# Selective state-space cross-attention followed by a top-2 mixture-of-experts layer

A Trainium2 kernel in raw Bass, and a series of changes to it. Each change is traced through the code, then its result is given.

Five engine programs run side by side and are ordered only by the semaphores in the code. The tensor engine does in-projection and convolution together, in one matmul group per batch pair and output half, and computes the x and dt projections; the scalar and vector engines build tanh gates, softplus and layer norms. The state-space part then walks `N2` steps, called states here, per batch pair: the tensor engine broadcasts B rows into banks 2 to 5 and C rows into banks 6 and 7 of `ps`, the scalar engine copies C rows and makes `decay`, the vector engine forms `drive` and scans, the gpsimd engine multiplies by C, and the tensor engine sums the products in banks 0 and 1. After a second norm, router logits choose two experts per token, and every expert's gate, up and down matmuls run with weights and activations split into high and low parts. Buffers such as `c_rows`, `state` and `drive` are reused between phases.

## The inputs

The reference program's inputs, by name, type and shape:

~~~text
x: float32 [4, 256, 256]
ctx_1024: float32 [4, 256, 128]
L0_xattn_in_proj_w: float32 [256, 128]
L0_xattn_conv_w: float32 [256, 4]
L0_xattn_conv_b: float32 [256]
L0_xattn_x_proj_w: float32 [40, 256]
L0_xattn_dt_proj_w: float32 [256, 8]
L0_xattn_dt_proj_b: float32 [256]
L0_xattn_A_log: float32 [256, 16]
L0_xattn_D: float32 [256]
L0_ffn_w_gate: float32 [256, 8]
L0_ffn_w1: float32 [8, 256, 512]
L0_ffn_w3: float32 [8, 256, 512]
L0_ffn_w2: float32 [8, 512, 256]
~~~

## The kernel

This version passes the check below.

~~~python
from contextlib import ExitStack
import concourse.bass as bass
from concourse import mybir
P = 128
ALU = mybir.AluOpType
ACT = mybir.ActivationFunctionType
F32 = mybir.dt.float32
F32R = mybir.dt.float32r
BF16 = mybir.dt.bfloat16
AX_X = mybir.AxisListType.X
EPS = 1e-5
SOFTCAP = 30.0
TOPK = 2
RS = 6
def xattn_ffn(nc, x, ctx_t, in_proj_t, conv_w_t, channel_rows, x_proj_rows, dt_proj_t, w_gate, w1, w3, w2, out):
    DM, B, L = ctx_t.shape
    DI = in_proj_t.shape[1]
    TAPS = conv_w_t.shape[0]
    DR = dt_proj_t.shape[0]
    DS = channel_rows.shape[1] - 3
    E, H, I = w1.shape
    assert DM == P and DI == L == H == 2 * P and DS == 16
    PAD = TAPS - 1
    ET = DI // P
    PAIRS = B // 2
    T = 2 * L
    NT = B * L // P
    N2 = DS // 2
    BCR = 2 * DS
    DT0 = 3 * BCR
    HK = H // P
    IT = I // P
    TG = B * L // T
    TT = T // P
    UE = TG * IT
    UB = 2 * UE
    WCOLS = 2 * HK * I + IT * H
    W3_AT, W2_AT = HK * I, 2 * HK * I
    with ExitStack() as ctx:
        def sb(name, shape, dt=F32):
            return ctx.enter_context(nc.sbuf_tensor(name, shape, dt))
        def sem(name):
            return ctx.enter_context(nc.semaphore(name))
        ctx_pad = sb("ctx_pad", [P, B, L + PAD])
        inw = sb("inw", [P, DI])
        tapw = sb("tapw", [P, TAPS, DI])
        channel = sb("channel", [P, ET, 3 + DS])
        conv_bias, dt_bias, dskip, alog = channel[:, :, 0], channel[:, :, 1], channel[:, :, 2], channel[:, :, 3:]
        half_conv_bias = sb("half_conv_bias", [P, ET])
        xpw = sb("xpw", [P, ET, DT0 + DR])
        dtw = sb("dtw", [P, DI])
        exp_alog = sb("exp_alog", [P, ET, DS])
        neg_a = sb("neg_a", [P, ET, DS])
        diag_d = sb("diag_d", [P, ET, P])
        ident = sb("ident", [P, P])
        ident_bc = sb("ident_bc", [P, BCR], BF16)
        select = sb("select", [P, BCR, P], BF16)
        xs = sb("xs", [P, NT, H])
        wg = sb("wg", [P, HK, E])
        wg_hi = sb("wg_hi", [P, HK, E], F32R)
        wg_lo = sb("wg_lo", [P, HK, E], F32R)
        tanh_t = sb("tanh_t", [P, PAIRS * ET, T])
        u = sb("u", [P, PAIRS * ET, T])
        convw = u[:, 0:2].rearrange("p n (k e) -> p (n k) e", e=DI)
        bc_round = sb("bc_round", [P, T], BF16)
        bc_mid = sb("bc_mid", [P, T], BF16)
        bc = sb("bc", [P, PAIRS, T], BF16)
        dt_lo = sb("dt_lo", [P, PAIRS, T])
        delta = sb("delta", [P, PAIRS * ET, 2, L])
        du = sb("du", [P, PAIRS * ET, T])
        stats = sb("stats", [P, NT, 6])
        mv = sb("mv", [P, NT, 2])
        rstd = sb("rstd", [P, NT])
        inv_var = sb("inv_var", [P, NT])
        half_rstd = sb("half_rstd", [P, NT])
        neg_half_mr = sb("neg_half_mr", [P, NT])
        zt = sb("zt", [P, NT, L])
        decay = sb("decay", [P, ET, 2, 2, L])
        drive = sb("drive", [P, ET, 2, T])
        state = sb("state", [P, ET, 2, T])
        c_rows = sb("c_rows", [P, 2, 2, T])
        prod = sb("prod", [P, ET, 2, T])
        sp_exp, sp_abs, sp_ln = state[:, 0], state[:, 1], drive[:, 0]
        sp_max, sp_round = drive[:, 1, 0], drive[:, 1, 1]
        half_t, bc_rest = c_rows[:, 0, 0], c_rows[:, 0, 1]
        z = prod[:].rearrange("p a b (c l) -> p (a b c) l", l=L)
        yg = tanh_t[:].rearrange("p n (b l) -> p n b l", b=2)
        stats2 = sb("stats2", [P, NT, 6])
        mv2 = sb("mv2", [P, NT, 2])
        rstd2 = sb("rstd2", [P, NT])
        inv_var2 = sb("inv_var2", [P, NT])
        xn = c_rows[:].rearrange("p a b (c h) -> p (a b c) h", h=H)
        xt_hi = sb("xt_hi", [P, HK, B * L], F32R)
        xt_lo = sb("xt_lo", [P, HK, B * L], F32R)
        lg_tanh = sb("lg_tanh", [P, NT, E])
        lg_max = sb("lg_max", [P, NT])
        lg_exp = sb("lg_exp", [P, NT, E])
        lg_sum = sb("lg_sum", [P, NT])
        probs = sb("probs", [P, NT, E + 8 - TOPK])
        top8 = sb("top8", [P, NT, 8])
        chosen = sb("chosen", [P, NT, 8])
        others = sb("others", [P, NT, E + 8 - TOPK])
        weight = sb("weight", [P, NT, E])
        w_raw = sb("w_raw", [P, WCOLS])
        w_hi = sb("w_hi", [P, 2, WCOLS], F32R)
        w_lo = sb("w_lo", [P, 2, WCOLS], F32R)
        g_tanh, g_silu2 = state[:, 0], state[:, 1]
        hid = drive[:, 0]
        hid_hi = sb("hid_hi", [P, 2, T], F32R)
        hid_lo = sb("hid_lo", [P, 2, T], F32R)
        ps = ctx.enter_context(nc.psum_tensor("ps", [P, 8, T], F32))
        s_small = sem("small_landed")
        s_vec = sem("vectors_landed")
        s_ctx = sem("ctx_landed")
        s_x = sem("x_landed")
        s_raw = sem("raw_landed")
        s_inw = sem("in_proj_landed")
        s_out = sem("out_stored")
        s_const = sem("constants_built")
        s_pad = sem("pads_cleared")
        s_tap = sem("tap_weights_ready")
        s_const_v = sem("vector_constants_ready")
        s_alog = sem("exp_alog_ready")
        s_conv = sem("conv_done")
        s_tanh = sem("conv_tanh_done")
        s_half = sem("conv_half_done")
        s_selm = sem("select_ready")
        s_u = sem("u_done")
        s_xp = sem("x_proj_done")
        s_bca = sem("bc_parts_scalar")
        s_bcv = sem("bc_parts_vector")
        s_dtlo = sem("dt_lo_ready")
        s_dt = sem("dt_proj_done")
        s_spa = sem("softplus_scalar_steps")
        s_spv = sem("softplus_vector_steps")
        s_du = sem("du_ready")
        s_ln1 = sem("ln1_steps")
        s_root = sem("variance_root_done")
        s_zt = sem("z_tanh_done")
        s_gz = sem("gated_z_ready")
        s_rows = sem("bc_rows_broadcast")
        s_crow = sem("c_rows_copied")
        s_decay = sem("decay_ready")
        s_drive = sem("drive_ready")
        s_state = sem("state_ready")
        s_prod = sem("prod_ready")
        s_sum = sem("prod_summed")
        s_open = sem("y_opened")
        s_yg = sem("yg_ready")
        s_yt = sem("y_turned")
        s_x1 = sem("x1_ready")
        s_ln2 = sem("ln2_steps")
        s_xn = sem("xn_ready")
        s_xt = sem("xn_turned")
        s_xhi = sem("xt_hi_ready")
        s_xlo = sem("xt_lo_ready")
        s_lg = sem("logits_done")
        s_rta = sem("router_scalar_steps")
        s_rtv = sem("router_vector_steps")
        s_whi = sem("w_hi_ready")
        s_wlo = sem("w_lo_ready")
        s_wg = sem("gate_weights_split")
        s_gate = sem("gate_done")
        s_up = sem("up_done")
        s_gt = sem("gate_tanh_done")
        s_gs = sem("gate_silu_done")
        s_hid = sem("hid_done")
        s_hhi = sem("hid_hi_done")
        s_hlo = sem("hid_lo_done")
        s_down = sem("down_unit_done")
        s_acc = sem("down_added")
        x_rows = x.rearrange("b (t p) h -> p (b t) h", p=P)
        out_rows = out.rearrange("b (t p) h -> p (b t) h", p=P)
        w1_d = w1.rearrange("e (k p) i -> e p k i", p=P)
        w3_d = w3.rearrange("e (k p) i -> e p k i", p=P)
        w2_d = w2.rearrange("e (k p) h -> e p k h", p=P)
        block = ctx.enter_context(nc.Block())
        @block.sync
        def _(sp):
            sp.dma_start(inw[:], in_proj_t).then_inc(s_inw, 16)
            sp.dma_start(convw, conv_w_t.rearrange("(o k) e -> o k e", o=1).to_broadcast((P, TAPS, DI))).then_inc(s_inw, 16)
            for b in range(B):
                sp.dma_start(ctx_pad[:, b, PAD:], ctx_t[:, b]).then_inc(s_ctx, 16)
            sp.dma_start(xpw[:], x_proj_rows.rearrange("(k p) c -> p k c", p=P)).then_inc(s_small, 16)
            sp.dma_start(dtw[DT0:DT0 + DR, :], dt_proj_t).then_inc(s_small, 16)
            sp.dma_start(wg[:], w_gate.rearrange("(k p) e -> p k e", p=P)).then_inc(s_small, 16)
            def load_expert(e):
                for at, w, k in ((0, w1_d, HK), (W3_AT, w3_d, HK), (W2_AT, w2_d, IT)):
                    sp.dma_start(w_raw[:, at:at + WCOLS // 3].rearrange("p (k i) -> p k i", k=k),
                                 w[e].rearrange("o p k i -> (o p) k i")).then_inc(s_raw, 16)
            load_expert(slice(0, 1))
            with sp.Fori(0, E - 1) as e:
                sp.wait_ge(s_whi, IT * e + IT)
                sp.wait_ge(s_wlo, IT * e + IT)
                load_expert(bass.ds(e + 1, 1))
            for g in range(TG):
                sp.wait_ge(s_acc, (E - 1) * TG * TT + (g + 1) * TT)
                sp.dma_start(out_rows[:, g * TT:(g + 1) * TT], xs[:, g * TT:(g + 1) * TT]).then_inc(s_out, 16)
            sp.wait_ge(s_out, 16 * TG)
        def over_state_pairs(engine, p, body):
            body(0)
            with engine.Fori(1, N2 // 2 - 1) as i:
                body(i)
            body(N2 // 2 - 1)
        def over_expert_pairs(engine, body):
            body(0, True, False)
            with engine.Fori(1, E // 2 - 1) as i:
                body(i, False, False)
            body(E // 2 - 1, False, True)
        @block.gpsimd
        def _(pool):
            pool.memset(ctx_pad[:, :, 0:PAD], 0.0).then_inc(s_pad, 1)
            pool.memset(ident_bc[:], 0.0).then_inc(s_pad, 1)
            pool.memset(ident[:], 0.0).then_inc(s_pad, 1)
            pool.wait_ge(s_pad, 2)
            for copy in range(3):
                pool.affine_select(out=ident_bc[:], in_=ident_bc[:], compare_op=ALU.not_equal, fill=1.0,
                                   base=-copy * BCR, pattern=[[-1, BCR]], channel_multiplier=1).then_inc(s_const, 1)
                pool.wait_ge(s_const, copy + 1)
            pool.wait_ge(s_pad, 3)
            pool.affine_select(out=ident[:], in_=ident[:], compare_op=ALU.not_equal, fill=1.0, base=0,
                               pattern=[[-1, P]], channel_multiplier=1).then_inc(s_const, 1)
            pool.memset(decay[:, :, :, :, 0:1].rearrange("p a b c o -> p (a b c) o"), 0.0).then_inc(s_pad, 1)
            pool.memset(probs[:], -1.0).then_inc(s_pad, 1)
            pool.memset(chosen[:], -1.0).then_inc(s_pad, 1)
            pool.wait_ge(s_gz, 1)
            for p in range(PAIRS):
                def c_products(i):
                    for par in range(2):
                        n2 = 2 * i + (p * N2 + par)
                        for et in range(ET):
                            n = ET * n2 + et
                            pool.wait_ge(s_state, n + 1)
                            pool.wait_ge(s_crow, n2 + 1)
                            if not (p == 0 and isinstance(i, int) and i == 0 and par == 0):
                                pool.wait_ge(s_sum, n - (ET - 1))
                            pool.tensor_tensor(prod[:, et], state[:, et], c_rows[:, par], ALU.mult).then_inc(s_prod, 1)
                over_state_pairs(pool, p, c_products)
            def split_low(e, j, q):
                n = WCOLS // IT
                pool.wait_ge(s_whi, IT * e + (q + 1))
                pool.tensor_tensor(w_lo[:, j, q * n:(q + 1) * n], w_raw[:, q * n:(q + 1) * n],
                                   w_hi[:, j, q * n:(q + 1) * n].bitcast(F32), ALU.subtract).then_inc(s_wlo, 1)
            for q in range(IT):
                split_low(0, 0, q)
            def expert_pair(i, first, last):
                for v in range(UB):
                    n = UB * i + v
                    pool.wait_ge(s_hhi, n + 1)
                    if not first or v >= 2:
                        pool.wait_ge(s_down, n - 1)
                    pool.tensor_tensor(hid_lo[:, v % 2], hid[:, v % 2], hid_hi[:, v % 2].bitcast(F32),
                                       ALU.subtract).then_inc(s_hlo, 1)
                    if 2 <= v % UE < 2 + IT and (v < UE or not last):
                        split_low(2 * i + (1 + v // UE), 1 - v // UE, v % UE - 2)
            over_expert_pairs(pool, expert_pair)
        @block.scalar
        def _(act):
            act.dma_start(channel[:], channel_rows.rearrange("(k p) c -> p k c", p=P)).then_inc(s_vec, 16)
            for g in range(TG):
                act.dma_start(xs[:, g * TT:(g + 1) * TT], x_rows[:, g * TT:(g + 1) * TT]).then_inc(s_x, 16)
            act.wait_ge(s_vec, 16)
            act.activation(exp_alog[:], alog, ACT.Exp).then_inc(s_alog, 1)
            act.wait_ge(s_ln1, 2 * NT + 2)
            act.activation(rstd[:], inv_var[:], ACT.Sqrt).then_inc(s_root, 1)
            act.wait_ge(s_const_v, 1)
            for n in range(PAIRS * ET):
                act.wait_ge(s_conv, n + 1)
                act.activation(tanh_t[:, n], ps[:, 2 + n], ACT.Tanh, scale=0.5,
                               bias=half_conv_bias[:, n % ET:n % ET + 1]).then_inc(s_tanh, 1)
            act.wait_ge(s_ln1, 2 * NT + RS + 2)
            for t in range(NT):
                act.activation(zt[:, t], xs[:, t], ACT.Tanh, scale=half_rstd[:, t:t + 1],
                               bias=neg_half_mr[:, t:t + 1]).then_inc(s_zt, 1)
            for p in range(PAIRS):
                act.wait_ge(s_xp, p + 1)
                if p:
                    act.wait_ge(s_bcv, 3 * p)
                act.activation(bc_round[0:DT0], ps[0:DT0, 6 + p], ACT.Copy).then_inc(s_bca, 1)
                act.activation(bc[0:BCR, p], ps[0:BCR, 6 + p], ACT.Copy).then_inc(s_bca, 1)
                act.activation(dt_lo[DT0:DT0 + DR, p], ps[DT0:DT0 + DR, 6 + p], ACT.Copy).then_inc(s_dtlo, 1)
                act.wait_ge(s_bcv, 3 * p + 1)
                act.activation(bc[BCR:2 * BCR, p], bc_rest[BCR:2 * BCR], ACT.Copy).then_inc(s_bca, 1)
                for et in range(ET):
                    act.wait_ge(s_dt, p * ET + et + 1)
                    act.activation(sp_abs[:, et], ps[:, 2 * p + et], ACT.Abs, bias=dt_bias[:, et:et + 1]).then_inc(s_spa, 1)
                for et in range(ET):
                    act.wait_ge(s_spa, 6 * p + et + 1)
                    if p:
                        act.wait_ge(s_spv, 4 * (et + 1))
                    act.activation(sp_exp[:, et], sp_abs[:, et], ACT.Exp, scale=-1.0).then_inc(s_spa, 1)
                for et in range(ET):
                    act.wait_ge(s_spa, 6 * p + ET + et + 1)
                    if p:
                        act.wait_ge(s_du, et + 1)
                    act.activation(sp_ln[:, et], sp_exp[:, et], ACT.Ln, bias=1.0).then_inc(s_spa, 1)
            neg_a_q = neg_a[:].rearrange("p k (i q) -> p k i q", q=4)
            act.wait_ge(s_pad, 4)
            act.wait_ge(s_const_v, 4)
            act.wait_ge(s_du, PAIRS * ET)
            for p in range(PAIRS):
                def decays(i):
                    for par in range(2):
                        n2 = 2 * i + (p * N2 + par)
                        start = p == 0 and isinstance(i, int) and i == 0
                        act.wait_ge(s_rows, n2 + 1)
                        if not start:
                            act.wait_ge(s_prod, ET * n2 - ET)
                        act.activation(c_rows[:, par], ps[:, 6:8], ACT.Copy).then_inc(s_crow, 1)
                        for et in range(ET):
                            if not (start and par == 0):
                                act.wait_ge(s_state, ET * n2 + et - (ET - 1))
                            for j in range(2):
                                act.activation(decay[:, et, j, :, 1:], delta[:, p * ET + et, :, 1:], ACT.Exp,
                                               scale=neg_a_q[:, et, i, 2 * par + j:2 * par + j + 1]).then_inc(s_decay, 1)
                over_state_pairs(act, p, decays)
            def split_high(j, q):
                n = WCOLS // IT
                act.activation(w_hi[:, j, q * n:(q + 1) * n], w_raw[:, q * n:(q + 1) * n], ACT.Copy).then_inc(s_whi, 1)
            act.wait_ge(s_raw, 48)
            for q in range(IT):
                split_high(0, q)
            act.wait_ge(s_ln2, 2 * NT + 2)
            act.activation(rstd2[:], inv_var2[:], ACT.Sqrt).then_inc(s_root, 1)
            for n in range(HK * TG):
                act.wait_ge(s_xt, n + 1)
                act.activation(xt_hi[:, n // TG, n % TG * T:(n % TG + 1) * T], ps[:, n], ACT.Copy).then_inc(s_xhi, 1)
            act.wait_ge(s_lg, 1)
            act.activation(lg_tanh[:], ps[:, 4, 0:NT * E].rearrange("p (t e) -> p t e", e=E), ACT.Tanh,
                           scale=1.0 / SOFTCAP).then_inc(s_rta, 1)
            act.wait_ge(s_rtv, 2)
            act.activation(lg_exp[:], lg_exp[:], ACT.Exp, scale=SOFTCAP).then_inc(s_rta, 1)
            def expert_pair(i, first, last):
                for v in range(UB):
                    n = UB * i + v
                    act.wait_ge(s_gate, n + 1)
                    if not first or v >= 2:
                        act.wait_ge(s_gs, n - 1)
                    act.activation(g_tanh[:, v % 2], ps[:, v % 2 * 2], ACT.Tanh, scale=0.5).then_inc(s_gt, 1)
                    if 2 <= v % UE < 2 + IT and (v < UE or not last):
                        if v % UE == 2:
                            act.wait_ge(s_raw, 96 * i + (96 + 48 * (v // UE)))
                            if not first or v >= UE:
                                act.wait_ge(s_down, UB * i + v // UE * UE)
                        split_high(1 - v // UE, v % UE - 2)
                    act.wait_ge(s_hid, n + 1)
                    if not first or v >= 2:
                        act.wait_ge(s_down, n - 1)
                    act.activation(hid_hi[:, v % 2], hid[:, v % 2], ACT.Copy).then_inc(s_hhi, 1)
            over_expert_pairs(act, expert_pair)
        @block.tensor
        def _(pe):
            pe.wait_ge(s_tap, 1)
            pe.wait_ge(s_pad, 1)
            pe.wait_ge(s_ctx, 16 * B)
            for n in range(PAIRS * ET):
                p, et = n // ET, n % ET
                for k in range(TAPS):
                    mm = pe.matmul(ps[:, 2 + n].rearrange("p (b l) -> p b l", b=2), tapw[:, k, et * P:(et + 1) * P],
                                   ctx_pad[:, 2 * p:2 * p + 2, k:k + L], start=(k == 0), stop=(k == TAPS - 1))
                mm.then_inc(s_conv, 1)
            pe.wait_ge(s_small, 48)
            for p in range(PAIRS):
                for k in range(ET):
                    pe.wait_ge(s_u, p * ET + k + 1)
                    mm = pe.matmul(ps[0:DT0 + DR, 6 + p], xpw[:, k, :], u[:, p * ET + k], start=(k == 0), stop=(k == ET - 1))
                mm.then_inc(s_xp, 1)
            for p in range(PAIRS):
                pe.wait_ge(s_dtlo, p + 1)
                for et in range(ET):
                    pe.matmul(ps[:, 2 * p + et], dtw[DT0:DT0 + DR, et * P:(et + 1) * P], dt_lo[DT0:DT0 + DR, p],
                              start=True, stop=True).then_inc(s_dt, 1)
            def broadcast_rows(p, i, par):
                for at, bank in ((0, 2 + 2 * par), (DS, 6)):
                    for j in range(2):
                        row = 4 * i + (at + 2 * par + j)
                        sel = select[0:DT0, row, :] if isinstance(row, int) else \
                            select[0:DT0, bass.ds(row, 1), :].rearrange("p o m -> p (o m)")
                        mm = pe.matmul(ps[:, bank + j], sel, bc[0:DT0, p], start=True, stop=True)
                mm.then_inc(s_rows, 1)
            pe.wait_ge(s_selm, 1)
            pe.wait_ge(s_bca, 3 * PAIRS)
            pe.wait_ge(s_bcv, 3 * PAIRS)
            pe.wait_ge(s_du, PAIRS * ET)
            broadcast_rows(0, 0, 0)
            pe.wait_ge(s_const_v, 3)
            for p in range(PAIRS):
                for et in range(ET):
                    if p:
                        pe.wait_ge(s_yg, ET * p)
                    pe.matmul(ps[:, et], diag_d[:, et], u[:, p * ET + et], start=True, stop=False,
                              skip_group_check=True)
                def sums(i):
                    for par in range(2):
                        n2 = 2 * i + (p * N2 + par)
                        final = par == 1 and isinstance(i, int) and i == N2 // 2 - 1
                        if not (final and p == PAIRS - 1):
                            if not (p == 0 and isinstance(i, int) and i == 0 and par == 0):
                                pe.wait_ge(s_drive, ET * n2)
                            pe.wait_ge(s_crow, n2 + 1)
                            if final:
                                broadcast_rows(p + 1, 0, 0)
                            elif par == 0:
                                broadcast_rows(p, i, 1)
                            else:
                                broadcast_rows(p, i + 1, 0)
                        for et in range(ET):
                            pe.wait_ge(s_prod, ET * n2 + (et + 1))
                            for j in range(2):
                                mm = pe.matmul(ps[:, et], ident[:], prod[:, et, j], start=False, stop=final and j == 1,
                                               skip_group_check=True)
                            mm.then_inc(s_sum, 1)
                over_state_pairs(pe, p, sums)
            for t in range(NT):
                p, b, half = t // 4, t // 2 % 2, t % 2
                pe.wait_ge(s_yg, ET * (p + 1))
                for et in range(ET):
                    mm = pe.transpose(ps[:, 2 + t // 2, half * DI + et * P:half * DI + (et + 1) * P],
                                      yg[:, p * ET + et, b, half * P:(half + 1) * P], ident[:])
                if half:
                    mm.then_inc(s_yt, 1)
            for n in range(HK * TG):
                k, g = n // TG, n % TG
                pe.wait_ge(s_xn, NT)
                for t in range(TT):
                    mm = pe.transpose(ps[:, n, t * P:(t + 1) * P], xn[:, g * TT + t, k * P:(k + 1) * P], ident[:])
                mm.then_inc(s_xt, 1)
            pe.wait_ge(s_wg, 2)
            pe.wait_ge(s_xhi, HK * TG)
            pe.wait_ge(s_xlo, HK * TG)
            for t in range(NT):
                for k in range(HK):
                    for m, (xa, wa) in enumerate(((xt_hi, wg_hi), (xt_hi, wg_lo), (xt_lo, wg_hi), (xt_lo, wg_lo))):
                        mm = pe.matmul(ps[:, 4, t * E:(t + 1) * E], xa[:, k, t * P:(t + 1) * P], wa[:, k],
                                       start=(k == 0 and m == 0), stop=(k == HK - 1 and m == 3))
            mm.then_inc(s_lg, 1)
            w1_of = lambda w, j, k, it: w[:, j, k * I + it * P:k * I + (it + 1) * P]
            w3_of = lambda w, j, k, it: w[:, j, W3_AT + k * I + it * P:W3_AT + k * I + (it + 1) * P]
            w2_of = lambda w, j, it: w[:, j, W2_AT + it * H:W2_AT + (it + 1) * H]
            def gate_up(i, v, first):
                n = UB * i + v
                j, g, it, par = v // UE % 2, v // IT % TG, v % IT, v % 2
                if v % UE == 0:
                    pe.wait_ge(s_wlo, 2 * IT * i + (v // UE * IT + IT - 1))
                for made, of, bank, freed in ((s_gate, w1_of, 2 * par, s_gs), (s_up, w3_of, 2 * par + 1, s_hid)):
                    if not (first and v < 2):
                        pe.wait_ge(freed, n - 1)
                    for k in range(HK):
                        for m, (wa, xa) in enumerate(((w_hi, xt_hi), (w_hi, xt_lo), (w_lo, xt_hi))):
                            mm = pe.matmul(ps[:, bank], of(wa, j, k, it), xa[:, k, g * T:(g + 1) * T],
                                           start=(k == 0 and m == 0), stop=(k == HK - 1 and m == 2))
                    mm.then_inc(made, 1)
            def down(i, v, first):
                n = UB * i + v
                j, g, it, par = v // UE, v // IT % TG, v % IT, v % 2
                if v % UE == 0:
                    pe.wait_ge(s_wlo, 2 * IT * i + (j * IT + IT))
                if it == 0 and not (first and j == 0):
                    pe.wait_ge(s_acc, 2 * TG * TT * i + ((j - 1) * TG * TT + (g + 1) * TT))
                pe.wait_ge(s_hhi, n + 1)
                pe.wait_ge(s_hlo, n + 1)
                for t in range(TT):
                    for m, (ha, wa) in enumerate(((hid_hi, w_hi), (hid_hi, w_lo), (hid_lo, w_hi))):
                        mm = pe.matmul(ps[:, 4 + 2 * g + t // 2, t % 2 * H:(t % 2 + 1) * H], ha[:, par, t * P:(t + 1) * P],
                                       w2_of(wa, j, it), start=(it == 0 and m == 0 and t % 2 == 0),
                                       stop=(it == IT - 1 and m == 2), skip_group_check=True)
                mm.then_inc(s_down, 1)
            pe.wait_ge(s_rta, 1)
            gate_up(0, 0, True)
            gate_up(0, 1, True)
            def expert_pair(i, first, last):
                for v in range(UB):
                    if v + 2 < UB or not last:
                        gate_up(i, v + 2, first)
                    down(i, v, first)
            over_expert_pairs(pe, expert_pair)
        @block.vector
        def _(dve):
            dve.wait_ge(s_vec, 16)
            dve.tensor_scalar(half_conv_bias[:], conv_bias, 0.5, None, ALU.mult).then_inc(s_const_v, 1)
            dve.wait_ge(s_inw, 32)
            dve.tensor_tensor(tapw[:], convw, inw[:].unsqueeze(1).to_broadcast((P, TAPS, DI)), ALU.mult).then_inc(s_tap, 1)
            dve.wait_ge(s_const, 4)
            for et in range(ET):
                dve.tensor_scalar(diag_d[:, et], ident[:], dskip[:, et:et + 1], None, ALU.mult).then_inc(s_const_v, 1)
            dve.tensor_copy(select[:], ident_bc[:].unsqueeze(2).to_broadcast((P, BCR, P))).then_inc(s_selm, 1)
            dve.wait_ge(s_alog, 1)
            dve.tensor_scalar(neg_a[:], exp_alog[:], -1.0, None, ALU.mult).then_inc(s_const_v, 1)
            def inverse_root(r, m, inv, steps, turn):
                at = 2 * NT
                dve.wait_ge(steps, at)
                dve.tensor_scalar(m[:, :, 1], m[:, :, 1], EPS, None, ALU.add).then_inc(steps, 1)
                dve.wait_ge(steps, at + 1)
                dve.reciprocal(inv[:], m[:, :, 1]).then_inc(steps, 1)
                dve.wait_ge(s_root, turn)
                dve.tensor_tensor(inv[:], r[:], r[:], ALU.mult).then_inc(steps, 1)
                dve.wait_ge(steps, at + 3)
                dve.tensor_tensor(inv[:], inv[:], m[:, :, 1], ALU.mult).then_inc(steps, 1)
                dve.wait_ge(steps, at + 4)
                dve.tensor_scalar(inv[:], inv[:], -0.5, 1.5, ALU.mult, ALU.add).then_inc(steps, 1)
                dve.wait_ge(steps, at + 5)
                dve.tensor_tensor(r[:], r[:], inv[:], ALU.mult).then_inc(steps, 1)
                dve.wait_ge(steps, at + RS)
            dve.wait_ge(s_x, 16 * TG)
            for t in range(NT):
                dve.bn_stats(stats[:, t], xs[:, t]).then_inc(s_ln1, 1)
            for t in range(NT):
                dve.wait_ge(s_ln1, t + 1)
                dve.bn_aggr(mv[:, t], stats[:, t]).then_inc(s_ln1, 1)
            inverse_root(rstd, mv, inv_var, s_ln1, 1)
            dve.tensor_scalar(half_rstd[:], rstd[:], 0.5, None, ALU.mult).then_inc(s_ln1, 1)
            dve.wait_ge(s_ln1, 2 * NT + RS + 1)
            dve.scalar_tensor_tensor(neg_half_mr[:], mv[:, :, 0], -1.0, half_rstd[:], ALU.mult, ALU.mult).then_inc(s_ln1, 1)
            for t in range(NT):
                dve.tensor_scalar(z[:, t], xs[:, t], mv[:, t, 0:1], rstd[:, t:t + 1], ALU.subtract, ALU.mult).then_inc(s_ln1, 1)
            for n in range(PAIRS * ET):
                if n:
                    dve.wait_ge(s_u, n)
                dve.wait_ge(s_tanh, n + 1)
                dve.tensor_scalar(half_t, ps[:, 2 + n], conv_bias[:, n % ET:n % ET + 1], 0.5, ALU.add, ALU.mult).then_inc(s_half, 1)
                dve.wait_ge(s_half, n + 1)
                dve.scalar_tensor_tensor(u[:, n], tanh_t[:, n], 1.0, half_t, ALU.add, ALU.mult).then_inc(s_u, 1)
            for p in range(PAIRS):
                dve.wait_ge(s_bca, 3 * p + 2)
                dve.wait_ge(s_dtlo, p + 1)
                dve.wait_ge(s_u, PAIRS * ET)
                if p:
                    dve.wait_ge(s_bca, 3 * p)
                    dve.wait_ge(s_bcv, 3 * p)
                dve.tensor_tensor(bc_rest[0:DT0], ps[0:DT0, 6 + p], bc_round[0:DT0], ALU.subtract).then_inc(s_bcv, 1)
                dve.wait_ge(s_bcv, 3 * p + 1)
                dve.tensor_copy(bc_mid[2 * BCR:DT0], bc_rest[2 * BCR:DT0]).then_inc(s_bcv, 1)
                dve.wait_ge(s_bcv, 3 * p + 2)
                dve.tensor_tensor(bc[2 * BCR:DT0, p], bc_rest[2 * BCR:DT0], bc_mid[2 * BCR:DT0], ALU.subtract).then_inc(s_bcv, 1)
                for et in range(ET):
                    n = p * ET + et
                    dve.wait_ge(s_spa, 6 * p + et + 1)
                    if n:
                        dve.wait_ge(s_spv, 5 * n)
                        dve.wait_ge(s_du, n)
                    dve.tensor_scalar(sp_max, ps[:, 2 * p + et], dt_bias[:, et:et + 1], 0.0, ALU.add, ALU.max).then_inc(s_spv, 1)
                    dve.wait_ge(s_spa, 6 * p + ET + et + 1)
                    dve.tensor_scalar(sp_round, sp_exp[:, et], 1.0, -1.0, ALU.add, ALU.add).then_inc(s_spv, 1)
                    dve.wait_ge(s_spv, 5 * n + 2)
                    dve.tensor_tensor(sp_round, sp_exp[:, et], sp_round, ALU.subtract).then_inc(s_spv, 1)
                    dve.wait_ge(s_spv, 5 * n + 3)
                    dve.tensor_tensor(sp_max, sp_max, sp_round, ALU.add).then_inc(s_spv, 1)
                    dve.wait_ge(s_spv, 5 * n + 4)
                    dve.wait_ge(s_spa, 6 * p + 2 * ET + et + 1)
                    flat = delta[:, n].rearrange("p b l -> p (b l)")
                    dve.tensor_tensor(flat, sp_max, sp_ln[:, et], ALU.add).then_inc(s_spv, 1)
                    dve.wait_ge(s_spv, 5 * n + 5)
                    dve.tensor_tensor(du[:, n], flat, u[:, n], ALU.mult).then_inc(s_du, 1)
            dve.wait_ge(s_zt, NT)
            dve.wait_ge(s_ln1, 3 * NT + RS + 2)
            dve.scalar_tensor_tensor(zt[:], zt[:], 1.0, z, ALU.add, ALU.mult).then_inc(s_gz, 1)
            gz = zt[:].rearrange("p (q b k) l -> p q b k l", q=PAIRS, b=2)
            def gate_y(p):
                for et in range(ET):
                    dve.wait_ge(s_sum, (p + 1) * N2 * ET)
                    dve.scalar_tensor_tensor(yg[:, p * ET + et], ps[:, et].rearrange("p (b l) -> p b l", b=2), 0.5,
                                             gz[:, p, :, et], ALU.mult, ALU.mult).then_inc(s_yg, 1)
            dve.wait_ge(s_du, PAIRS * ET)
            dve.wait_ge(s_gz, 1)
            for p in range(PAIRS):
                def scans(i):
                    for par in range(2):
                        n2 = 2 * i + (p * N2 + par)
                        start = p == 0 and isinstance(i, int) and i == 0 and par == 0
                        dve.wait_ge(s_rows, n2 + 1)
                        for et in range(ET):
                            if not start:
                                dve.wait_ge(s_state, ET * n2 + et - (ET - 1))
                            dve.tensor_tensor(drive[:, et], du[:, p * ET + et].unsqueeze(1).to_broadcast((P, 2, T)),
                                              ps[:, 2 + 2 * par:4 + 2 * par], ALU.mult).then_inc(s_drive, 1)
                        for et in range(ET):
                            n = ET * n2 + et
                            dve.wait_ge(s_drive, n + 1)
                            dve.wait_ge(s_decay, 2 * n + 2)
                            if not start:
                                dve.wait_ge(s_prod, n - (ET - 1))
                            dve.tensor_tensor_scan(state[:, et].rearrange("p j t -> p (j t)"),
                                                   decay[:, et].rearrange("p j b l -> p (j b l)"),
                                                   drive[:, et].rearrange("p j t -> p (j t)"),
                                                   0.0, ALU.mult, ALU.add).then_inc(s_state, 1)
                        if p and isinstance(i, int) and i == 0 and par == 0:
                            gate_y(p - 1)
                over_state_pairs(dve, p, scans)
            dve.wait_ge(s_small, 48)
            dve.tensor_copy(wg_hi[:], wg[:]).then_inc(s_wg, 1)
            dve.wait_ge(s_wg, 1)
            dve.tensor_tensor(wg_lo[:], wg[:], wg_hi[:].bitcast(F32), ALU.subtract).then_inc(s_wg, 1)
            gate_y(PAIRS - 1)
            for b in range(B):
                dve.wait_ge(s_yt, b + 1)
                x1 = xs[:, 2 * b:2 * b + 2].rearrange("p t h -> p (t h)")
                dve.wait_ge(s_ln1, 3 * NT + RS + 2)
                dve.wait_ge(s_zt, NT)
                dve.tensor_tensor(x1, x1, ps[:, 2 + b], ALU.add).then_inc(s_x1, 1)
            for t in range(NT):
                dve.wait_ge(s_x1, t // 2 + 1)
                dve.bn_stats(stats2[:, t], xs[:, t]).then_inc(s_ln2, 1)
            for t in range(NT):
                dve.wait_ge(s_ln2, t + 1)
                dve.bn_aggr(mv2[:, t], stats2[:, t]).then_inc(s_ln2, 1)
            inverse_root(rstd2, mv2, inv_var2, s_ln2, 2)
            dve.wait_ge(s_prod, PAIRS * N2 * ET)
            for t in range(NT):
                dve.tensor_scalar(xn[:, t], xs[:, t], mv2[:, t, 0:1], rstd2[:, t:t + 1], ALU.subtract, ALU.mult).then_inc(s_xn, 1)
            for n in range(HK * TG):
                dve.wait_ge(s_xhi, n + 1)
                cols = slice(n % TG * T, (n % TG + 1) * T)
                dve.tensor_tensor(xt_lo[:, n // TG, cols], ps[:, n], xt_hi[:, n // TG, cols].bitcast(F32),
                                  ALU.subtract).then_inc(s_xlo, 1)
            over_e = lambda a: a.unsqueeze(2).to_broadcast((P, NT, E))
            steps = [0]
            def step(instruction):
                steps[0] += 1
                instruction.then_inc(s_rtv, 1)
                dve.wait_ge(s_rtv, steps[0])
            dve.wait_ge(s_rta, 1)
            step(dve.tensor_reduce(lg_max[:], lg_tanh[:], AX_X, ALU.max))
            step(dve.tensor_tensor(lg_exp[:], lg_tanh[:], over_e(lg_max[:]), ALU.subtract))
            dve.wait_ge(s_rta, 2)
            step(dve.tensor_reduce(lg_sum[:], lg_exp[:], AX_X, ALU.add))
            step(dve.reciprocal(lg_sum[:], lg_sum[:]))
            dve.wait_ge(s_pad, 6)
            step(dve.tensor_tensor(probs[:, :, 0:E], lg_exp[:], over_e(lg_sum[:]), ALU.mult))
            for t in range(NT):
                dve.max(top8[:, t], probs[:, t, 0:E]).then_inc(s_rtv, 1)
            steps[0] += NT
            dve.wait_ge(s_rtv, steps[0])
            step(dve.tensor_copy(chosen[:, :, 0:TOPK], top8[:, :, 0:TOPK]))
            for t in range(NT):
                dve.match_replace(others[:, t], chosen[:, t], probs[:, t], 0.0).then_inc(s_rtv, 1)
            steps[0] += NT
            dve.wait_ge(s_rtv, steps[0])
            step(dve.tensor_tensor(weight[:], probs[:, :, 0:E], others[:, :, 0:E], ALU.subtract))
            weight_q = weight[:].rearrange("p t (i j) -> p t i j", j=2)
            def add_expert(i, j, g):
                dve.wait_ge(s_down, UB * i + (j * UE + (g + 1) * IT))
                for t in range(TT):
                    a = g * TT + t
                    dve.scalar_tensor_tensor(xs[:, a], ps[:, 4 + 2 * g + t // 2, t % 2 * H:(t % 2 + 1) * H],
                                             weight_q[:, a, i, j:j + 1], xs[:, a], ALU.mult, ALU.add).then_inc(s_acc, 1)
            def expert_pair(i, first, last):
                for v in range(UB):
                    n = UB * i + v
                    dve.wait_ge(s_gt, n + 1)
                    if not first or v >= 2:
                        dve.wait_ge(s_hid, n - 1)
                    dve.scalar_tensor_tensor(g_silu2[:, v % 2], g_tanh[:, v % 2], 1.0, ps[:, v % 2 * 2], ALU.add,
                                             ALU.mult).then_inc(s_gs, 1)
                    dve.wait_ge(s_gs, n + 1)
                    dve.wait_ge(s_up, n + 1)
                    if not first or v >= 2:
                        dve.wait_ge(s_hlo, n - 1)
                    dve.scalar_tensor_tensor(hid[:, v % 2], g_silu2[:, v % 2], 0.5, ps[:, v % 2 * 2 + 1], ALU.mult,
                                             ALU.mult).then_inc(s_hid, 1)
                    if v == 2 and not first:
                        add_expert(i - 1, 1, TG - 1)
                    if v in (6, 10, 14):
                        add_expert(i, (v - 3) // UE, (v - 3) // IT % TG)
            over_expert_pairs(dve, expert_pair)
            add_expert(E // 2 - 1, 1, TG - 1)
def kernel(x, ctx_1024, L0_xattn_in_proj_w, L0_xattn_conv_w, L0_xattn_conv_b, L0_xattn_x_proj_w, L0_xattn_dt_proj_w,
           L0_xattn_dt_proj_b, L0_xattn_A_log, L0_xattn_D, L0_ffn_w_gate, L0_ffn_w1, L0_ffn_w3, L0_ffn_w2):
    import numpy as np
    import concourse.bacc as bacc
    from concourse.bass_utils import run_bass_kernel_spmd
    x_proj_t = np.transpose(L0_xattn_x_proj_w)
    dt_rank = L0_xattn_dt_proj_w.shape[1]
    given = {
        "x": x, "ctx_t": np.transpose(ctx_1024, (2, 0, 1)), "in_proj_t": np.transpose(L0_xattn_in_proj_w),
        "conv_w_t": np.transpose(L0_xattn_conv_w),
        "channel_rows": np.concatenate([L0_xattn_conv_b[:, None], L0_xattn_dt_proj_b[:, None],
                                        L0_xattn_D[:, None], L0_xattn_A_log], axis=1),
        "x_proj_rows": np.concatenate([x_proj_t[:, dt_rank:]] * 3 + [x_proj_t[:, :dt_rank]], axis=1),
        "dt_proj_t": np.transpose(L0_xattn_dt_proj_w),
        "w_gate": L0_ffn_w_gate, "w1": L0_ffn_w1, "w3": L0_ffn_w3, "w2": L0_ffn_w2,
    }
    nc = bacc.Bacc("TRN2", target_bir_lowering=False, num_devices=1)
    arrays, args = {}, {}
    for name, a in given.items():
        a = np.ascontiguousarray(a)
        arrays[f"in_{name}"] = a
        args[name] = nc.dram_tensor(f"in_{name}", a.shape, mybir.dt.from_np(a.dtype), kind="ExternalInput").ap()
    out = nc.dram_tensor("out", x.shape, F32, kind="ExternalOutput").ap()
    xattn_ffn(nc, **args, out=out)
    r = run_bass_kernel_spmd(nc, [arrays], core_ids=[0])
    return r.results[0]["out"]
~~~

## The check

Each version is built for the chip and then run in the instruction-level simulator with its race detector on. The run must end, and the outputs must be finite and agree with the reference within bounds. A version can fail by a data race (a PSUM bank conflict among them), a semaphore race, a deadlock, NaN or inf, wrong values, a read of memory that it has not written, or a refusal by the build. The simulator fills memory that was never written with NaN and refuses most reads of bytes that still belong to an earlier tile.

## Change 1, to the kernel above

~~~diff
--- before.py
+++ after.py
@@ -383,6 +383,8 @@
             pe.wait_ge(s_bcv, 3 * PAIRS)
             pe.wait_ge(s_du, PAIRS * ET)
             broadcast_rows(0, 0, 0)
+            pe.wait_ge(s_crow, 1)
+            broadcast_rows(0, 0, 1)
             pe.wait_ge(s_const_v, 3)
             for p in range(PAIRS):
                 for et in range(ET):
@@ -393,17 +395,15 @@
                 def sums(i):
                     for par in range(2):
                         n2 = 2 * i + (p * N2 + par)
-                        final = par == 1 and isinstance(i, int) and i == N2 // 2 - 1
-                        if not (final and p == PAIRS - 1):
-                            if not (p == 0 and isinstance(i, int) and i == 0 and par == 0):
-                                pe.wait_ge(s_drive, ET * n2)
-                            pe.wait_ge(s_crow, n2 + 1)
-                            if final:
-                                broadcast_rows(p + 1, 0, 0)
-                            elif par == 0:
-                                broadcast_rows(p, i, 1)
+                        last = isinstance(i, int) and i == N2 // 2 - 1
+                        final = last and par == 1
+                        if not (last and p == PAIRS - 1):
+                            pe.wait_ge(s_drive, ET * n2 + ET)
+                            pe.wait_ge(s_crow, n2 + 2)
+                            if last:
+                                broadcast_rows(p + 1, 0, par)
                             else:
-                                broadcast_rows(p, i + 1, 0)
+                                broadcast_rows(p, i + 1, par)
                         for et in range(ET):
                             pe.wait_ge(s_prod, ET * n2 + (et + 1))
                             for j in range(2):
~~~

The tensor engine now broadcasts the rows of two states before the sums begin and, inside `sums`, broadcasts the rows of state `n2 + 2` instead of `n2 + 1`. Two things are to be checked: whether each broadcast overwrites its pair of banks among 2 to 5, and banks 6 and 7, only after their last readers, and whether the wait for `s_crow` at `n2 + 2` can always be met.

`broadcast_rows` writes banks `2 + 2 * par` and the one above, then banks 6 and 7. State `n2 + 2` has the same `par` as `n2`, so its pair of banks was last filled for `n2`. The readers are the two `drive` products of `n2`, which bring `s_drive` to `2 * n2 + 2`, the value of `pe.wait_ge(s_drive, ET * n2 + ET)`. Banks 6 and 7 hold the rows of `n2 + 1`, and the copy of those raises `s_crow` to `n2 + 2`. Before the loop `pe.wait_ge(s_crow, 1)` separates states 0 and 1 likewise, and `pe.wait_ge(s_du, PAIRS * ET)` covers the convolution's reads of banks 4 and 5. Each overwrite follows its last reader.

The copy for `n2 + 1` needs `s_rows` at `n2 + 2`; that broadcast stands at `n2 - 1`, or before the loop for state 1. Outside the first body it needs `s_prod` at `2 * n2`, the products through `n2 - 1`, whose `s_sum` waits reach only to `n2 - 2`. The `decay` work ahead of it needs scans of `n2 - 1`. All of this precedes the tensor engine's wait, so the wait is met.

Verdict: it passes the check.

Result: the version passed the check.

## Change 2, to the kernel above

~~~diff
--- before.py
+++ after.py
@@ -383,6 +383,8 @@
             pe.wait_ge(s_bcv, 3 * PAIRS)
             pe.wait_ge(s_du, PAIRS * ET)
             broadcast_rows(0, 0, 0)
+            pe.wait_ge(s_crow, 1)
+            broadcast_rows(0, 0, 1)
             pe.wait_ge(s_const_v, 3)
             for p in range(PAIRS):
                 for et in range(ET):
~~~

The tensor engine waits for `s_crow` to reach 1 and calls `broadcast_rows(0, 0, 1)` before the sums begin, while `sums` keeps its own broadcasts and waits. Two things are to be checked: whether each `s_rows` wait at `n2 + 1` still stands for the broadcast of that state's rows, and whether every broadcast in `sums` writes banks 6 and 7 only after `c_rows` has taken their previous contents.

Each call of `broadcast_rows` adds 1 to `s_rows`. The two early calls bring it to 2, for states 0 and 1. In `sums` at `n2` = 0 the branch `broadcast_rows(p, i, 1)` issues state 1 again as the third increment, and state 2 becomes the fourth. From state 2 on, a wait at `n2 + 1` is met one broadcast early. That is a fault, but it first acts at state 2.

At `n2` = 0 the repeated broadcast stands behind `pe.wait_ge(s_crow, n2 + 1)`, which asks for 1. The early `pe.wait_ge(s_crow, 1)` has already seen that value, so nothing is held. The scalar engine's copy for state 1 waits only for `s_rows` at 2, which the early call supplies, and `start` skips its `s_prod` wait. It reads `ps[:, 6:8]` while the tensor engine may be writing state 1's C rows into bank 6 a second time, on all partitions.

No wait orders that write and that read. The Trainium skill's PSUM page says such a pairing in one bank and quadrant collides whichever columns the two touch: this is a data race.

Verdict: it fails with a data race.

Result: the version failed with a data race.

~~~text
PsumBankConflict: PSUM bank conflict (core 0): Activation READ(ps) and the earlier PE WRITE(ps) both use PSUM bank 6, partitions 0-31, and nothing orders them: the earlier instruction is PE instruction #37 and engine Activation is only synchronized with PE instructions through #32. Two engines may not access one 2048-byte PSUM bank within the same 32-partition quadrant at the same time, reads included and whether or not their bytes overlap (here partitions 0-127 on PE and 0-127 on Activation): the bank is one single-ported RAM per partition and the hardware does not arbitrate. On trn2 the NEFF runs to completion and NRT reports TRAINIUM_NC_ERROR_TYPE_PSUM_COLLISION (NRT_EXEC_COMPLETED_WITH_ERR, code 1004), a colliding read can return corrupted data and a colliding Activation or DVE write is mostly dropped; measured for every pairing of a PE write, an Activation read or write and a DVE read or write in one block, clean across quadrants and across banks. Order the two with a semaphore wait, or put them on different banks. (neuron-cc's scheduler fences such pairs, in a pass concourse does not run; Tile serializes the accesses to each PSUM bank.)
[cut]
~~~

## Change 3, on top of change 1

~~~diff
--- before.py
+++ after.py
@@ -383,8 +383,6 @@
             pe.wait_ge(s_bcv, 3 * PAIRS)
             pe.wait_ge(s_du, PAIRS * ET)
             broadcast_rows(0, 0, 0)
-            pe.wait_ge(s_crow, 1)
-            broadcast_rows(0, 0, 1)
             pe.wait_ge(s_const_v, 3)
             for p in range(PAIRS):
                 for et in range(ET):
~~~

The early `broadcast_rows(0, 0, 1)` and its wait on `s_crow` are removed, while `sums` still broadcasts the rows of state `n2 + 2`. Two things are to be checked: whether the rows of state 1 are broadcast and counted in `s_rows` at their place in the order, and whether the first wait in `sums` for `s_crow` at `n2 + 2` can be met.

Before the loop only `broadcast_rows(0, 0, 0)` runs, and `s_rows` is 1. In `sums` at `n2` = 0, `last` is false, so the call is `broadcast_rows(p, i + 1, par)` with arguments 0, 1, 0: the rows of state 2. At `n2` = 1 it is 0, 1, 1, state 3. The second increment of `s_rows` would thus stand for state 2, and state 1 would be scanned with rows that are not its own. That fault lies behind a wait that has to be passed first.

At `n2` = 0 the tensor engine waits for `s_drive` at 2, which the two products of state 0 supply from `s_rows` at 1. It then waits for `s_crow` at 2. The copy for state 0 gives 1; the copy for state 1 stands behind `act.wait_ge(s_rows, n2 + 1)`, which asks for 2. The broadcast that would make `s_rows` 2 follows the tensor engine's own wait.

The circle is closed. The vector engine also stops at `s_rows` 2, and gpsimd, after two products, at `s_state` 3. The kernel deadlocks.

Verdict: it deadlocks.

Result: the version deadlocked.

~~~text
DeadlockException: Deadlock detected!
simulate(): machine quiescent with 34 timeline(s) still parked — deadlock:
  core 0 I-125: parked on SemWait { wait: SyncWait { sync_type: semaphore, id: 133, ant_name: Some("state_ready"), wait_mode: sem_ge_imm, wait_value: Some(3), wait_reg: None }, receive_overhead_ns: 8 }
  core 0 I-1283: parked on DeviceAcquire { device: Engine { engine: PE, component: WAIT_STAGE }, role: OTHER, parts: DeviceParts { mask: 65535, mode: 0 } }
  core 0 I-1283: parked on SemWait { wait: SyncWait { sync_type: semaphore, id: 130, ant_name: Some("c_rows_copied"), wait_mode: sem_ge_imm, wait_value: Some(2), wait_reg: None }, receive_overhead_ns: 29 }
  core 0 I-1284: parked on DeviceAcquire { device: Engine { engine: PE, component: WAIT_STAGE }, role: OTHER, parts: DeviceParts { mask: 65535, mode: 0 } }
[cut]
~~~

## Change 4, to the kernel above

~~~diff
--- before.py
+++ after.py
@@ -383,6 +383,8 @@
             pe.wait_ge(s_bcv, 3 * PAIRS)
             pe.wait_ge(s_du, PAIRS * ET)
             broadcast_rows(0, 0, 0)
+            pe.wait_ge(s_crow, 1)
+            broadcast_rows(0, 0, 1)
             pe.wait_ge(s_const_v, 3)
             for p in range(PAIRS):
                 for et in range(ET):
@@ -514,15 +516,15 @@
             for t in range(NT):
                 dve.tensor_scalar(z[:, t], xs[:, t], mv[:, t, 0:1], rstd[:, t:t + 1], ALU.subtract, ALU.mult).then_inc(s_ln1, 1)
             for n in range(PAIRS * ET):
+                dve.wait_ge(s_conv, n + 1)
                 if n:
                     dve.wait_ge(s_u, n)
-                dve.wait_ge(s_tanh, n + 1)
                 dve.tensor_scalar(half_t, ps[:, 2 + n], conv_bias[:, n % ET:n % ET + 1], 0.5, ALU.add, ALU.mult).then_inc(s_half, 1)
                 dve.wait_ge(s_half, n + 1)
+                dve.wait_ge(s_tanh, n + 1)
                 dve.scalar_tensor_tensor(u[:, n], tanh_t[:, n], 1.0, half_t, ALU.add, ALU.mult).then_inc(s_u, 1)
             for p in range(PAIRS):
-                dve.wait_ge(s_bca, 3 * p + 2)
-                dve.wait_ge(s_dtlo, p + 1)
+                dve.wait_ge(s_bca, 3 * p + 1)
                 dve.wait_ge(s_u, PAIRS * ET)
                 if p:
                     dve.wait_ge(s_bca, 3 * p)
@@ -534,7 +536,7 @@
                 dve.tensor_tensor(bc[2 * BCR:DT0, p], bc_rest[2 * BCR:DT0], bc_mid[2 * BCR:DT0], ALU.subtract).then_inc(s_bcv, 1)
                 for et in range(ET):
                     n = p * ET + et
-                    dve.wait_ge(s_spa, 6 * p + et + 1)
+                    dve.wait_ge(s_dt, n + 1)
                     if n:
                         dve.wait_ge(s_spv, 5 * n)
                         dve.wait_ge(s_du, n)
~~~

`broadcast_rows(0, 0, 1)` is also called before the sums, and several vector-engine waits on the scalar engine's `ps` reads become waits on the data alone or move later. Two things are to be checked: whether `s_rows` at `n2 + 1` still stands for each state's own broadcast, and whether vector and scalar reads of one `ps` bank may be left unordered.

The two early calls bring `s_rows` to 2, and `sums` at `n2` = 0 issues state 1 again through `broadcast_rows(p, i, 1)` as the third increment. The wait for state 2 at 3 is then met by a repeat of state 1, which is a fault. All broadcasts stand behind `pe.wait_ge(s_du, PAIRS * ET)`, however, and `du` needs every `u`, so the convolution loop is reached first.

There, for `n` = 0, the matmul group for bank 2 raises `s_conv` to 1. The scalar engine waits for that value and reads `ps[:, 2 + n]` for `tanh_t`. The vector engine now waits for the same value and reads the same bank into `half_t`; its `dve.wait_ge(s_tanh, n + 1)` stands after this read, and the scalar engine's Tanh does not wait for `s_half`. Both reads cover 128 partitions, and neither is ordered against the other.

The Trainium skill's PSUM page counts a ScalarE read against a VectorE read of one bank and quadrant as a collision that corrupts data. Bank 2 is a data race. The loosened `s_bca` and `s_dt` waits open the same kind of pair later.

Verdict: it fails with a data race.

Result: the version failed with a data race.

~~~text
PsumBankConflict: PSUM bank conflict (core 0): Activation READ(ps) and the earlier DVE READ(ps) both use PSUM bank 2, partitions 0-31, and nothing orders them: the earlier instruction is DVE instruction #39 and engine Activation is only synchronized with DVE instructions through #24. Two engines may not access one 2048-byte PSUM bank within the same 32-partition quadrant at the same time, reads included and whether or not their bytes overlap (here partitions 0-127 on DVE and 0-127 on Activation): the bank is one single-ported RAM per partition and the hardware does not arbitrate. On trn2 the NEFF runs to completion and NRT reports TRAINIUM_NC_ERROR_TYPE_PSUM_COLLISION (NRT_EXEC_COMPLETED_WITH_ERR, code 1004), a colliding read can return corrupted data and a colliding Activation or DVE write is mostly dropped; measured for every pairing of a PE write, an Activation read or write and a DVE read or write in one block, clean across quadrants and across banks. Order the two with a semaphore wait, or put them on different banks. (neuron-cc's scheduler fences such pairs, in a pass concourse does not run; Tile serializes the accesses to each PSUM bank.)
[cut]
~~~

## Change 5, on top of change 1

~~~diff
--- before.py
+++ after.py
@@ -297,13 +297,17 @@
             neg_a_q = neg_a[:].rearrange("p k (i q) -> p k i q", q=4)
             act.wait_ge(s_pad, 4)
             act.wait_ge(s_const_v, 4)
-            act.wait_ge(s_du, PAIRS * ET)
-            for p in range(PAIRS):
+            act.wait_ge(s_du, ET)
+            for p in range(PAIRS):
+                if p:
+                    act.wait_ge(s_du, ET * (p + 1))
                 def decays(i):
                     for par in range(2):
                         n2 = 2 * i + (p * N2 + par)
                         start = p == 0 and isinstance(i, int) and i == 0
                         act.wait_ge(s_rows, n2 + 1)
+                        if start and par:
+                            act.wait_ge(s_bcv, 3 * PAIRS)
                         if not start:
                             act.wait_ge(s_prod, ET * n2 - ET)
                         act.activation(c_rows[:, par], ps[:, 6:8], ACT.Copy).then_inc(s_crow, 1)
~~~

The scalar engine waits for `s_du` pair by pair before `decays`, and a wait for `s_bcv` at `3 * PAIRS` precedes the second `c_rows` copy. Two things are to be checked: whether the first copy into `c_rows[:, 0]` follows the last use of `half_t` and `bc_rest`, which share its bytes, and whether `delta` for pair `p` is complete before its `decay` activations read it.

`half_t` and `bc_rest` are `c_rows[:, 0, 0]` and `c_rows[:, 0, 1]`, and the copy for `par` = 0 overwrites both. That copy waits for `s_rows` at 1. The tensor engine raises it only after `pe.wait_ge(s_bca, 3 * PAIRS)`, `pe.wait_ge(s_bcv, 3 * PAIRS)` and `pe.wait_ge(s_du, PAIRS * ET)`. The first covers the scalar engine's reads of `bc_rest`, the second the vector engine's writes and reads of it. The `s_bcv` steps themselves follow `dve.wait_ge(s_u, PAIRS * ET)`, so the last read of `half_t`, which makes `u`, is done too. The first copy is ordered through `s_rows`; the new `s_bcv` wait before the second copy finds its count already reached.

The vector engine writes `delta[:, n]`, waits for `s_spv` at `5 * n + 5`, and then computes `du[:, n]`, raising `s_du` to `n + 1`. Pair `p` uses `n` from `2 * p` to `2 * p + 1`, so a count of `2 * (p + 1)` covers it. `act.wait_ge(s_du, ET)` gives 2 for pair 0, and `act.wait_ge(s_du, ET * (p + 1))` gives 4 for pair 1. Each `decay` activation therefore reads finished `delta` values.

Verdict: it passes the check.

Result: the version passed the check.
